# A change to a kernel

A Trainium2 kernel in Tile. Each change is traced through the code before it is run; then its result is given, and at the end why.

## The inputs

From the reference program:

~~~python
kernel_name = 'mk_adj_preln_d2_adj_512_4bbcff'
def setup_inputs(seed: int = 0):
    np.random.seed(seed)
    _w = jnp.asarray
    def _rec_inputs():
        import jax
        import jax.numpy as jnp
        _gk = jax.random.key(seed)
        x = -0.0003929 + 0.9999 * jax.random.normal(jax.random.fold_in(_gk, 1), (128, 128, 512), jnp.float32)
        _w = (1.0 + jnp.arange(128, dtype=jnp.float32)) ** -0.5
        _w = _w / _w.mean()
        _pij = jnp.clip(0.0625 * _w[:, None] * _w[None, :], 0.0, 1.0)
        _a = jax.random.uniform(jax.random.fold_in(_gk, 2), (128, 128)) < _pij
        _a = jnp.logical_or(_a, jnp.eye(128, dtype=bool))
        _af = _a.astype(jnp.float32)
        _af = _af * jax.random.uniform(jax.random.fold_in(_gk, 3), (128, 128), jnp.float32, 0.05, 1)
        adj = _af
        return x, adj
    x, adj = _rec_inputs()
    def _L0_gnn_setup():
        import jax, jax.numpy as jnp
        import numpy as np
        B, N, D, O = (8, 4096, 512, 512)
        key = jax.random.key(seed)
        k1, k2, k3, k4 = jax.random.split(key, 4)
        x = jax.random.normal(k1, (B, N, D), dtype=jnp.float32)
        adj = jax.random.uniform(k2, (N, N), dtype=jnp.float32)
        weight = jax.random.normal(k3, (D, O), dtype=jnp.float32) * 0.02
        bias = jax.random.normal(k4, (O,), dtype=jnp.float32) * 0.02
        return {'x': x, 'adj': adj, 'weight': weight, 'bias': bias}
    _L0_gnn_all = _L0_gnn_setup()
    _L0_gnn_in = {k: v for k, v in _L0_gnn_all.items() if k in ('weight', 'bias', )}
    del _L0_gnn_all
    def _L1_gnn_setup():
        import jax, jax.numpy as jnp
        import numpy as np
        B, N, D, H = (16, 1025, 512, 8)
        LN_EPS = 1e-05
        def _make_mask(key, n):
            n_proto = n - 1
            adj = jax.random.bernoulli(key, 0.03, (n_proto, n_proto)).astype(jnp.float32)
            adj = jnp.clip(adj + adj.T + jnp.eye(n_proto, dtype=jnp.float32), 0.0, 1.0)
            mask = jnp.zeros((n, n), dtype=jnp.float32)
            mask = mask.at[0, :].set(1.0).at[:, 0].set(1.0)
            mask = mask.at[1:, 1:].set(adj)
            return mask
        key = jax.random.key(seed)
        ks = jax.random.split(key, 7)
        s = 1.0 / np.sqrt(D)
        return {'x': jax.random.normal(ks[0], (B, N, D), dtype=jnp.float32), 'w_qkv': jax.random.uniform(ks[1], (D, 3 * D), dtype=jnp.float32, minval=-s, maxval=s), 'w_proj': jax.random.uniform(ks[2], (D, D), dtype=jnp.float32, minval=-s, maxval=s), 'b_proj': jnp.zeros((D,), dtype=jnp.float32), 'ln_gamma': jnp.ones((D,), dtype=jnp.float32), 'ln_beta': jnp.zeros((D,), dtype=jnp.float32), 'attn_mask': _make_mask(ks[3], N)}
    _L1_gnn_all = _L1_gnn_setup()
    _L1_gnn_in = {k: v for k, v in _L1_gnn_all.items() if k in ('w_qkv', 'w_proj', 'b_proj', 'ln_gamma', 'ln_beta', )}
    del _L1_gnn_all
    return {
        "x": x,
        "adj": adj,
        "L0_gnn_weight": _L0_gnn_in["weight"],
        "L0_gnn_bias": _L0_gnn_in["bias"],
        "L1_gnn_w_qkv": _L1_gnn_in["w_qkv"],
        "L1_gnn_w_proj": _L1_gnn_in["w_proj"],
        "L1_gnn_b_proj": _L1_gnn_in["b_proj"],
        "L1_gnn_ln_gamma": _L1_gnn_in["ln_gamma"],
        "L1_gnn_ln_beta": _L1_gnn_in["ln_beta"],
    }
~~~

## The kernel

This version passes the check below.

~~~python
import heapq
from contextlib import ExitStack
import concourse.bass as bass
import concourse.tile as tile
from concourse import mybir
from concourse.masks import make_identity
from concourse._compat import with_exitstack
F32 = mybir.dt.float32
AF = mybir.ActivationFunctionType
ALU = mybir.AluOpType
AX = mybir.AxisListType
P = 128
EPS = 1e-5
MASKED = 1e30
@with_exitstack
def kernel_body(
    ctx: ExitStack,
    tc: tile.TileContext,
    x: bass.AP,
    adj: bass.AP,
    w0: bass.AP,
    b0: bass.AP,
    w_qkv: bass.AP,
    w_proj: bass.AP,
    b_proj: bass.AP,
    gamma: bass.AP,
    beta: bass.AP,
    out: bass.AP,
):
    nc = tc.nc
    B, N, D = x.shape
    H = 8
    HD = D // H
    C = D // P
    G = 4
    Q, R = 4, 32
    assert N == P and HD * 2 == P and B % G == 0
    scale = HD ** -0.5
    const = ctx.enter_context(tc.tile_pool(name="const", bufs=1))
    work = ctx.enter_context(tc.tile_pool(name="work", bufs=2))
    stat = ctx.enter_context(tc.tile_pool(name="stat", bufs=4))
    dram = ctx.enter_context(tc.tile_pool(name="dram", bufs=3, space=bass.MemoryType.DRAM))
    psum = ctx.enter_context(tc.tile_pool(name="psum", bufs=2, space=bass.MemoryType.PSUM))
    ctx.enter_context(tc.manual_schedule())
    X, H0, YT, X1, X1D, H1, H1T, LEFT, QKT, V, S, PT, OT = ({} for _ in range(13))
    def mm_psum(name):
        return psum.tile([P, 512], F32, tag="mm", name=name)
    def load(i):
        X[i] = work.tile([P, D], F32, name="x", bufs=5)
        nc.sync.dma_start(out=X[i], in_=x[i])
    LOAD = 12
    for i in range(2):
        load(i)
    ident = const.tile([P, P], F32)
    make_identity(nc, ident)
    minus_half = const.tile([P, 1], F32)
    nc.vector.memset(minus_half, -0.5)
    adj_sb = const.tile([P, P], F32)
    nc.sync.dma_start(out=adj_sb, in_=adj)
    b0_b = const.tile([P, D], F32)
    nc.sync.dma_start(out=b0_b, in_=b0.partition_broadcast(P))
    w0_sb = const.tile([P, C, D], F32)
    nc.sync.dma_start(out=w0_sb, in_=w0.rearrange("(c p) o -> p c o", p=P))
    wqk_sb = const.tile([P, 7, 2, D], F32)
    wv_sb = const.tile([P, 7, 2, D // 2], F32)
    wp_sb = const.tile([P, C, D], F32)
    bp_b = const.tile([P, D], F32)
    gamma_b = const.tile([P, D], F32)
    beta_b = const.tile([P, D], F32)
    def load_layer1():
        for w, lo in ((wqk_sb, 0), (wv_sb, 2 * D)):
            n = w.shape[3]
            for k, row, col in ((0, 0, 0), (4, 0, 1), (5, 1, 0), (3, 1, 1)):
                nc.sync.dma_start(out=w[:, k], in_=w_qkv[row * 2 * P:(row + 1) * 2 * P, lo + col * n:lo + (col + 1) * n]
                                  .rearrange("(c p) o -> p c o", p=P))
        nc.sync.dma_start(out=wp_sb, in_=w_proj.rearrange("(c p) o -> p c o", p=P))
        for t, src in ((bp_b, b_proj), (gamma_b, gamma), (beta_b, beta)):
            nc.sync.dma_start(out=t, in_=src.partition_broadcast(P))
    def combine_weights():
        for w in (wqk_sb, wv_sb):
            nc.vector.tensor_tensor(w[:, 1], w[:, 4], w[:, 0], op=ALU.subtract)
            nc.vector.tensor_tensor(w[:, 2], w[:, 3], w[:, 1], op=ALU.subtract)
            nc.vector.tensor_tensor(w[:, 4], w[:, 3], w[:, 4], op=ALU.subtract)
            nc.vector.tensor_tensor(w[:, 6], w[:, 5], w[:, 2], op=ALU.subtract)
    adjT = const.tile([P, P], F32)
    pa = mm_psum("pa")
    nc.tensor.transpose(pa[:, :P], adj_sb, ident)
    nc.scalar.copy(adjT, pa[:, :P])
    maskb = const.tile([P, P], F32)
    edge = const.tile([P, P], F32)
    some = const.tile([P, 1], F32)
    nc.vector.tensor_scalar(edge, adj_sb, 0.0, None, op0=ALU.not_equal)
    nc.vector.tensor_reduce(some, edge, AX.X, ALU.max)
    nc.vector.reciprocal(some, some)
    nc.vector.tensor_scalar(some, some, 0.0, None, op0=ALU.mult)
    nc.vector.tensor_scalar(edge, edge, 1.0, MASKED, op0=ALU.subtract, op1=ALU.mult)
    nc.vector.tensor_scalar(maskb, edge, some, None, op0=ALU.add)
    def stats_of(src):
        st = stat.tile([P, nc.vector.BN_STATS_DIM], F32, name="st")
        nc.vector.bn_stats(st, src)
        mv = stat.tile([P, nc.vector.BN_AGGR_DIM], F32, name="mv")
        nc.vector.bn_aggr(mv, st)
        ve = stat.tile([P, 1], F32, name="ve")
        nc.vector.tensor_scalar(ve, mv[:, 1:2], EPS, None, op0=ALU.add)
        rs = stat.tile([P, 1], F32, name="rs")
        nc.gpsimd.tensor_tensor(rs, ve, minus_half, op=ALU.pow)
        return mv[:, 0:1], rs
    def exchange(t, dst, src):
        w = src.shape[2]
        d = dram.tile([P, Q, w], F32, name=f"d{w}")
        nc.sync.dma_start(out=d, in_=src)
        put(t + 3, exchange_back, dst, d)
    def exchange_back(dst, d):
        for q in range(Q):
            nc.sync.dma_start(out=dst[q * R:(q + 1) * R, :, :],
                              in_=d[:, q, :].rearrange("(n r) w -> r n w", n=Q))
    def relu_norm(dst, src, mean, rs):
        shift = stat.tile([P, 1], F32, name="shift")
        nc.vector.tensor_scalar(shift, mean, rs, -1.0, op0=ALU.mult, op1=ALU.mult)
        nc.scalar.activation(dst, src, AF.Relu, bias=shift, scale=rs)
    def norm0(i, t):
        x_ = X[i]
        h0 = H0[i] = work.tile([P, D], F32, name="h0", bufs=2)
        mv, rs = stats_of(x_)
        put(t + 3.5, relu_norm, h0, x_, mv, rs)
        put(t + 5, lambda: nc.gpsimd.tensor_tensor(x_, x_, b0_b, op=ALU.add))
    def mix(i, t):
        p = mm_psum("pmix")
        for c in range(C):
            nc.tensor.matmul(p[:, c * P:(c + 1) * P], lhsT=H0[i][:, c * P:(c + 1) * P], rhs=adjT,
                             start=True, stop=True)
        YT[i] = work.tile([P, C, P], F32, name="yT")
        put(t + 1, lambda: nc.scalar.copy(YT[i].rearrange("p c n -> p (c n)"), p))
        del H0[i]
    def layer0(i, t):
        p = mm_psum("pl0")
        for c in range(C):
            nc.tensor.matmul(p, lhsT=YT[i][:, c, :], rhs=w0_sb[:, c, :], start=(c == 0), stop=(c == C - 1))
        del YT[i]
        put(t + 3.7, norm1, i, t + 3.7, p)
    def norm1(i, t, p):
        X1[i] = work.tile([P, D], F32, name="x1", bufs=3)
        nc.vector.tensor_tensor(X1[i], p, X.pop(i), op=ALU.add)
        put(t + 3.5, norm1_out, i, t + 3.5, *stats_of(X1[i]))
    def norm1_out(i, t, mean, rs):
        h1 = work.tile([P, Q, C, R], F32, name="h1")
        relu_norm(h1.rearrange("p q c r -> p c q r"), X1[i].rearrange("p (c q r) -> p c q r", c=C, q=Q),
                  mean, rs)
        H1[i] = work.tile([P, Q, C * R], F32, name="h1x")
        exchange(t + 1.5, H1[i], h1.rearrange("p q c r -> p q (c r)"))
        nc.gpsimd.tensor_tensor(X1[i], X1[i], beta_b, op=ALU.add)
        X1D[i] = dram.tile([P, D], F32, name="x1d", bufs=14)
        nc.sync.dma_start(out=X1D[i], in_=X1.pop(i))
    def reload(i):
        X1[i] = work.tile([P, D], F32, name="x1b", bufs=2)
        nc.sync.dma_start(out=X1[i], in_=X1D.pop(i))
    def flip(i):
        g, j = divmod(i, G)
        if j == 0:
            H1T[g] = work.tile([P, C, G, P], F32, name="h1T")
        nc.vector.transpose(H1T[g][:, :, j, :].rearrange("p c (q r) -> p q c r", q=Q),
                            H1.pop(i).rearrange("p q (c r) -> p q c r", c=C))
    def left_factors(g):
        h = H1T[g]
        a11, a12, a21, a22 = (h[:, c:c + 2, b:b + 2, :] for b in (0, 2) for c in (0, 2))
        s1, s2, s3, s4 = (work.tile([P, 2, 2, P], F32, name=f"sum{k}", bufs=1) for k in range(4))
        nc.gpsimd.tensor_tensor(s1, a21, a22, op=ALU.add)
        nc.gpsimd.tensor_tensor(s2, s1, a11, op=ALU.subtract)
        nc.gpsimd.tensor_tensor(s4, a12, s2, op=ALU.subtract)
        nc.gpsimd.tensor_tensor(s3, a11, a21, op=ALU.subtract)
        LEFT[g] = (a11, s1, s2, s4, s3, a12, a22)
    def product(g, kind, k, p):
        left = LEFT[g][k]
        for half in range(2):
            for c in range(2):
                if kind == "v":
                    lhsT, rhs = left[:, c, half, :], wv_sb[:, k, c, :]
                else:
                    m = 2 * kind + half
                    lhsT, rhs = wqk_sb[:, k, c, m * P:(m + 1) * P], left[:, c].rearrange("p b n -> p (b n)")
                first = k in (0, 1, 5)
                nc.tensor.matmul(p[:, half, :], lhsT=lhsT, rhs=rhs, start=first and half == 0 and c == 0,
                                 stop=k in (3, 5, 6) and c == 1, skip_group_check=True)
    def chain(g):
        qa, qb = (work.tile([P, 2 * C, 2, P], F32, name="qkT", bufs=3) for _ in range(2))
        QKT[g] = (qa, qb)
        copy = nc.scalar.copy
        def add(c, p):
            nc.vector.tensor_tensor(c, p, c, op=ALU.add)
        for kind in (0, 1, "v"):
            if kind == "v":
                va, vb = (work.tile([P, 2, D], F32, name="v", bufs=3) for _ in range(2))
                V[g] = (va, vb)
                outs = [t[:, :, n * 2 * P:(n + 1) * 2 * P] for t in (va, vb) for n in range(2)]
            else:
                outs = [t[:, n * C + 2 * kind:n * C + 2 * kind + 2].rearrange("p m b n -> p m (b n)")
                        for t in (qa, qb) for n in range(2)]
            c11, c12, c21, c22 = outs
            banks = {}
            for k, (bank, f, c) in enumerate((("cx", copy, c11), ("cy", copy, c22), ("cx", copy, c12), ("cy", add, c12),
                                              ("cx", add, c22), ("cz", add, c11), ("cx", copy, c21))):
                t = yield
                if k in (0, 1, 5):
                    banks[bank] = psum.tile([P, 2, 2 * P], F32, tag=bank, name=bank, bufs=2 if bank == "cx" else 1)
                product(g, kind, k, banks[bank])
                put(t + 2, f, c, banks[bank])
    def scores(i, t):
        g, j = divmod(i, G)
        qk = QKT[g][j // 2]
        ps = [psum.tile([P, C, P], F32, tag="at", name=f"ps{e}") for e in range(2)]
        for c in range(C):
            for e in range(2):
                r = slice(e * HD, (e + 1) * HD)
                nc.tensor.matmul(ps[e][:, c, :], lhsT=qk[r, c, j % 2, :], rhs=qk[r, C + c, j % 2, :],
                                 start=True, stop=True)
        put(t + 1.2, softmax_mask, i, t + 1.2, ps)
    def softmax_mask(i, t, ps):
        s = work.tile([P, 2 * C, P], F32, name="s", bufs=1)
        m4 = maskb.unsqueeze(1).to_broadcast([P, C, P])
        for e in range(2):
            nc.vector.tensor_tensor(s[:, e * C:(e + 1) * C, :], ps[e], m4, op=ALU.add)
        mx = stat.tile([P, H], F32, name="mx")
        nc.vector.tensor_reduce(mx, s, AX.X, ALU.max)
        nc.vector.tensor_scalar(mx, mx, -scale, None, op0=ALU.mult)
        put(t + 3, softmax_exp, i, t + 3, s, mx)
    def softmax_exp(i, t, s, shift):
        e = work.tile([P, Q, H, R], F32, name="e", bufs=1)
        sm = stat.tile([P, H], F32, name="sm")
        def exps(heads):
            for h in heads:
                nc.scalar.activation(e[:, :, h, :], s[:, h, :].rearrange("p (q r) -> p q r", q=Q), AF.Exp,
                                     bias=shift[:, h:h + 1], scale=scale, accum_out=sm[:, h:h + 1])
        exps(range(H // 2))
        put(t + 2, exps, range(H // 2, H))
        put(t + 4.2, softmax_divide, i, t + 4.2, e, sm)
    def softmax_divide(i, t, e, sm):
        nc.vector.reciprocal(sm, sm)
        nc.gpsimd.tensor_tensor(e, e, sm.unsqueeze(1).unsqueeze(3).to_broadcast([P, Q, H, R]), op=ALU.mult)
        S[i] = work.tile([P, Q, H * R], F32, name="sx", bufs=1)
        exchange(t + 2, S[i], e.rearrange("p q h r -> p q (h r)"))
    def flip_probs(i):
        PT[i] = work.tile([P, 2 * C, P], F32, name="pT")
        nc.vector.transpose(PT[i].rearrange("p h (q r) -> p q h r", q=Q),
                            S.pop(i).rearrange("p q (h r) -> p q h r", h=H))
    def attend(i, t):
        v = V[i // G][i % G // 2][:, i % 2, :]
        p = mm_psum("po").rearrange("p (c n) -> p c n", c=C)
        for c in range(C):
            for e in range(2):
                h = (2 * c + e) * HD
                nc.tensor.matmul(p[e * HD:(e + 1) * HD, c, :], lhsT=v[:, h:h + HD],
                                 rhs=PT[i][:, e * C + c, :], start=True, stop=True)
        OT[i] = work.tile([P, C, P], F32, name="oT")
        put(t + 1.2, nc.scalar.copy, OT[i], p)
        del PT[i]
    def project(i, t):
        p = mm_psum("pp")
        for c in range(C):
            nc.tensor.matmul(p, lhsT=OT[i][:, c, :], rhs=wp_sb[:, c, :], start=(c == 0), stop=(c == C - 1))
        del OT[i]
        put(t + 3.7, finish, i, t + 3.7, p)
    def finish(i, t, p):
        o = work.tile([P, D], F32, name="o")
        nc.vector.tensor_tensor(o, p, bp_b, op=ALU.add)
        mean, rs = stats_of(o)
        t_ = work.tile([P, D], F32, name="t", bufs=2)
        nc.vector.scalar_tensor_tensor(t_, o, mean, gamma_b, op0=ALU.subtract, op1=ALU.mult)
        nc.gpsimd.tensor_tensor(o, o, X1.pop(i), op=ALU.add)
        put(t + 8, finish_out, i, t_, rs, o)
    def finish_out(i, t_, rs, o):
        nc.vector.scalar_tensor_tensor(t_, t_, rs, o, op0=ALU.mult, op1=ALU.add)
        nc.sync.dma_start(out=out[i], in_=t_)
    later = []
    def put(t, f, *a):
        heapq.heappush(later, (t, len(seq), f, a))
        seq.append(None)
    seq = []
    SLOT = 19.0
    def at(t, f, i, timed=True):
        if 0 <= i < B:
            put(t, f, i, *((t,) if timed else ()))
    def step(t, c):
        c.send(t)
    for i in range(-LOAD, B + 3):
        t = i * SLOT
        at(t, load, i + LOAD, False)
        if i == 2 - LOAD:
            put(t, load_layer1)
        at(t + 0.5, scores, i)
        at(t + 1, norm0, i + 10)
        at(t + 3, project, i - 2)
        at(t + 4, reload, i - 1, False)
        at(t + 8, mix, i + 9)
        at(t + 9, flip, i + 7, False)
        at(t + 11, layer0, i + 8)
        at(t + 11, flip_probs, i - 1, False)
        at(t + 15.8, attend, i - 1)
    def begin(g, t):
        c = chain(g)
        next(c)
        n = 0
        for j in range(G):
            for at_ in (1.5, 6.5, 9.2, 14.3, 17) + ((18,) if j == G - 1 else ()):
                put(t + j * SLOT + at_, steps, c, t + j * SLOT + at_)
    def steps(c, t):
        try:
            c.send(t)
        except StopIteration:
            pass
    put(-6 * SLOT, combine_weights)
    for g in range(B // G):
        t = ((g - 1) * G + 1) * SLOT
        put(t - 5, left_factors, g)
        put(t + 0.1, begin, g, t)
    while later:
        t, _, f, a = heapq.heappop(later)
        f(*a)
_INS = ["x", "adj", "L0_gnn_weight", "L0_gnn_bias", "L1_gnn_w_qkv", "L1_gnn_w_proj", "L1_gnn_b_proj",
        "L1_gnn_ln_gamma", "L1_gnn_ln_beta"]
_OUTS = [((128, 128, 512), "float32")]
def kernel(**inputs):
    import numpy as _np
    import concourse.bacc as _bacc
    import concourse.tile as _tile
    from concourse import mybir as _mybir
    from concourse.bass_utils import run_bass_kernel_spmd as _run
    nc = _bacc.Bacc("TRN2", target_bir_lowering=False, num_devices=1)
    arrays, args = {}, []
    for name in _INS:
        a = _np.ascontiguousarray(inputs[name])
        arrays[f"in_{name}_dram"] = a
        args.append(nc.dram_tensor(f"in_{name}_dram", a.shape, _mybir.dt.from_np(a.dtype), kind="ExternalInput").ap())
    for i, (shape, dtype) in enumerate(_OUTS):
        dt = _mybir.dt.from_np(_np.dtype(dtype))
        args.append(nc.dram_tensor(f"out_{i}_dram", shape, dt, kind="ExternalOutput").ap())
    with _tile.TileContext(nc) as tc:
        kernel_body(tc, *args)
    r = _run(nc, [arrays], core_ids=[0])
    got = tuple(r.results[0][f"out_{i}_dram"] for i in range(len(_OUTS)))
    return got[0]
~~~

## The check

Each version is built for the chip and then run in the instruction-level simulator with its race detector on. The run must end, and the outputs must be finite and agree with the reference within bounds. A version can fail by a data race, a semaphore race, a deadlock, NaN or inf, wrong values, a read of memory that it has not written, or a refusal by the build. The simulator fills memory that was never written with NaN and refuses most reads of bytes that still belong to an earlier tile. Tile gives a tile its slot at its first write; tiles of one tag take their slots in the order in which the code first writes them, while other ready work may be reordered; a deadlock over slots is found when the kernel is built.

## Change 1, to the kernel above

~~~diff
--- before.py
+++ after.py
@@ -34,67 +34,87 @@
     C = D // P
     G = 4
     Q, R = 4, 32
+    F = D // 2
     assert N == P and HD * 2 == P and B % G == 0
     scale = HD ** -0.5
     const = ctx.enter_context(tc.tile_pool(name="const", bufs=1))
     work = ctx.enter_context(tc.tile_pool(name="work", bufs=2))
-    stat = ctx.enter_context(tc.tile_pool(name="stat", bufs=4))
+    stat = ctx.enter_context(tc.tile_pool(name="stat", bufs=8))
     dram = ctx.enter_context(tc.tile_pool(name="dram", bufs=3, space=bass.MemoryType.DRAM))
-    psum = ctx.enter_context(tc.tile_pool(name="psum", bufs=2, space=bass.MemoryType.PSUM))
+    psum = ctx.enter_context(tc.tile_pool(name="psum", bufs=1, space=bass.MemoryType.PSUM))
     ctx.enter_context(tc.manual_schedule())
-    X, H0, YT, X1, X1D, H1, H1T, LEFT, QKT, V, S, PT, OT = ({} for _ in range(13))
-    def mm_psum(name):
-        return psum.tile([P, 512], F32, tag="mm", name=name)
+    X, H0, YT, X1, X1D, H1, H1T, WQ, QKT, V, S, PT, OT, O, X1B, LEFT0, LEFT1, LEFT2 = ({} for _ in range(18))
     def load(i):
-        X[i] = work.tile([P, D], F32, name="x", bufs=5)
+        X[i] = work.tile([P, D], F32, name="x", bufs=6)
         nc.sync.dma_start(out=X[i], in_=x[i])
-    LOAD = 12
     for i in range(2):
         load(i)
+    adj_sb = const.tile([P, P], F32)
+    nc.sync.dma_start(out=adj_sb, in_=adj)
+    w0_sb = const.tile([P, 7, 2, F], F32)
+    wp_sb = const.tile([P, 7, 2, F], F32)
+    b0_b = const.tile([P, D], F32)
+    bp_b = const.tile([P, D], F32)
+    gamma_b = const.tile([P, D], F32)
+    beta_b = const.tile([P, D], F32)
+    def block(w, row, col):
+        return w[row * F:(row + 1) * F, col:col + F].rearrange("(c p) o -> p c o", p=P)
+    def load_square(w_sb, w):
+        for k, row, col in ((0, 0, 0), (4, 0, F), (5, 1, 0), (3, 1, F)):
+            nc.sync.dma_start(out=w_sb[:, k], in_=block(w, row, col))
+    def broadcast(t, src):
+        nc.sync.dma_start(out=t, in_=src.partition_broadcast(P))
+    def combine(eng, b11, b12, b21, b22, t1, t2, t3, t4):
+        eng.tensor_tensor(t1, b12, b11, op=ALU.subtract)
+        eng.tensor_tensor(t2, b22, t1, op=ALU.subtract)
+        eng.tensor_tensor(t3, b22, b12, op=ALU.subtract)
+        eng.tensor_tensor(t4, b21, t2, op=ALU.subtract)
+    def combine_square(eng, w):
+        combine(eng, w[:, 0], w[:, 4], w[:, 5], w[:, 3], w[:, 1], w[:, 2], w[:, 4], w[:, 6])
+    load_square(w0_sb, w0)
+    for i in range(2, 4):
+        load(i)
+    broadcast(b0_b, b0)
+    KINDS = range(3)
+    def qkv_block(kind, row, col):
+        return block(w_qkv, row, 2 * D + col * F if kind == 2 else col * D + kind * F)
+    SUMS = {(kind, k): dram.tile([P, 2, F], F32, name=f"wt{kind}{k}", bufs=1) for kind in KINDS for k in (1, 2, 4, 6)}
+    def weight_tile(name, **kw):
+        return work.tile([P, 2, F], F32, name=name, **kw)
+    def combine_qkv(eng, kind):
+        b = []
+        for row, col in ((0, 0), (0, 1), (1, 0), (1, 1)):
+            t = weight_tile("wq", bufs=5)
+            nc.sync.dma_start(out=t, in_=qkv_block(kind, row, col))
+            b.append(t)
+        sums = [work.tile([P, D], F32, name=n, bufs=b_).rearrange("p (c o) -> p c o", c=2)
+                for n, b_ in (("o", 3), ("o", 3), ("t", 2), ("t", 2))]
+        combine(eng, *b, *sums)
+        for k, t in zip((1, 2, 4, 6), sums):
+            nc.sync.dma_start(out=SUMS[kind, k], in_=t)
+    def fetch(g, kind, k):
+        t = WQ[g, kind, k] = weight_tile("wq", bufs=5)
+        plain = {0: (0, 0), 3: (1, 1), 5: (1, 0)}
+        nc.sync.dma_start(out=t, in_=qkv_block(kind, *plain[k]) if k in plain else SUMS[kind, k])
     ident = const.tile([P, P], F32)
     make_identity(nc, ident)
     minus_half = const.tile([P, 1], F32)
     nc.vector.memset(minus_half, -0.5)
-    adj_sb = const.tile([P, P], F32)
-    nc.sync.dma_start(out=adj_sb, in_=adj)
-    b0_b = const.tile([P, D], F32)
-    nc.sync.dma_start(out=b0_b, in_=b0.partition_broadcast(P))
-    w0_sb = const.tile([P, C, D], F32)
-    nc.sync.dma_start(out=w0_sb, in_=w0.rearrange("(c p) o -> p c o", p=P))
-    wqk_sb = const.tile([P, 7, 2, D], F32)
-    wv_sb = const.tile([P, 7, 2, D // 2], F32)
-    wp_sb = const.tile([P, C, D], F32)
-    bp_b = const.tile([P, D], F32)
-    gamma_b = const.tile([P, D], F32)
-    beta_b = const.tile([P, D], F32)
-    def load_layer1():
-        for w, lo in ((wqk_sb, 0), (wv_sb, 2 * D)):
-            n = w.shape[3]
-            for k, row, col in ((0, 0, 0), (4, 0, 1), (5, 1, 0), (3, 1, 1)):
-                nc.sync.dma_start(out=w[:, k], in_=w_qkv[row * 2 * P:(row + 1) * 2 * P, lo + col * n:lo + (col + 1) * n]
-                                  .rearrange("(c p) o -> p c o", p=P))
-        nc.sync.dma_start(out=wp_sb, in_=w_proj.rearrange("(c p) o -> p c o", p=P))
-        for t, src in ((bp_b, b_proj), (gamma_b, gamma), (beta_b, beta)):
-            nc.sync.dma_start(out=t, in_=src.partition_broadcast(P))
-    def combine_weights():
-        for w in (wqk_sb, wv_sb):
-            nc.vector.tensor_tensor(w[:, 1], w[:, 4], w[:, 0], op=ALU.subtract)
-            nc.vector.tensor_tensor(w[:, 2], w[:, 3], w[:, 1], op=ALU.subtract)
-            nc.vector.tensor_tensor(w[:, 4], w[:, 3], w[:, 4], op=ALU.subtract)
-            nc.vector.tensor_tensor(w[:, 6], w[:, 5], w[:, 2], op=ALU.subtract)
     adjT = const.tile([P, P], F32)
-    pa = mm_psum("pa")
-    nc.tensor.transpose(pa[:, :P], adj_sb, ident)
-    nc.scalar.copy(adjT, pa[:, :P])
     maskb = const.tile([P, P], F32)
-    edge = const.tile([P, P], F32)
-    some = const.tile([P, 1], F32)
-    nc.vector.tensor_scalar(edge, adj_sb, 0.0, None, op0=ALU.not_equal)
-    nc.vector.tensor_reduce(some, edge, AX.X, ALU.max)
-    nc.vector.reciprocal(some, some)
-    nc.vector.tensor_scalar(some, some, 0.0, None, op0=ALU.mult)
-    nc.vector.tensor_scalar(edge, edge, 1.0, MASKED, op0=ALU.subtract, op1=ALU.mult)
-    nc.vector.tensor_scalar(maskb, edge, some, None, op0=ALU.add)
+    def turn_adj():
+        pa = psum.tile([P, P], F32, tag="at", name="pa", bufs=2)
+        nc.tensor.transpose(pa, adj_sb, ident)
+        nc.scalar.copy(adjT, pa)
+    def make_mask():
+        edge = const.tile([P, P], F32)
+        some = const.tile([P, 1], F32)
+        nc.vector.tensor_scalar(edge, adj_sb, 0.0, None, op0=ALU.not_equal)
+        nc.vector.tensor_reduce(some, edge, AX.X, ALU.max)
+        nc.vector.reciprocal(some, some)
+        nc.vector.tensor_scalar(some, some, 0.0, None, op0=ALU.mult)
+        nc.vector.tensor_scalar(edge, edge, 1.0, MASKED, op0=ALU.subtract, op1=ALU.mult)
+        nc.vector.tensor_scalar(maskb, edge, some, None, op0=ALU.add)
     def stats_of(src):
         st = stat.tile([P, nc.vector.BN_STATS_DIM], F32, name="st")
         nc.vector.bn_stats(st, src)
@@ -105,6 +125,10 @@
         rs = stat.tile([P, 1], F32, name="rs")
         nc.gpsimd.tensor_tensor(rs, ve, minus_half, op=ALU.pow)
         return mv[:, 0:1], rs
+    def relu_norm(dst, src, mean, rs):
+        shift = stat.tile([P, 1], F32, name="shift")
+        nc.vector.tensor_scalar(shift, mean, rs, -1.0, op0=ALU.mult, op1=ALU.mult)
+        nc.scalar.activation(dst, src, AF.Relu, bias=shift, scale=rs)
     def exchange(t, dst, src):
         w = src.shape[2]
         d = dram.tile([P, Q, w], F32, name=f"d{w}")
@@ -114,10 +138,30 @@
         for q in range(Q):
             nc.sync.dma_start(out=dst[q * R:(q + 1) * R, :, :],
                               in_=d[:, q, :].rearrange("(n r) w -> r n w", n=Q))
-    def relu_norm(dst, src, mean, rs):
-        shift = stat.tile([P, 1], F32, name="shift")
-        nc.vector.tensor_scalar(shift, mean, rs, -1.0, op0=ALU.mult, op1=ALU.mult)
-        nc.scalar.activation(dst, src, AF.Relu, bias=shift, scale=rs)
+    def left_factors(a11, a12, a21, a22, name):
+        s1, s2, s3, s4 = (work.tile(list(a11.shape), F32, name=f"{name}{k}", bufs=1) for k in range(4))
+        nc.gpsimd.tensor_tensor(s1, a21, a22, op=ALU.add)
+        nc.gpsimd.tensor_tensor(s2, s1, a11, op=ALU.subtract)
+        nc.gpsimd.tensor_tensor(s4, a12, s2, op=ALU.subtract)
+        nc.gpsimd.tensor_tensor(s3, a11, a21, op=ALU.subtract)
+        return a11, s1, s2, s4, s3, a12, a22
+    PLAN = (("x", "start", 0), ("y", "start", 3), ("x", "start", 1), ("y", "add", 1), ("x", "add", 3),
+            ("z", "add", 0), ("x", "start", 2))
+    def seven(tags, product, start, results, after):
+        banks = {}
+        for k, (b, how, n) in enumerate(PLAN):
+            t = yield
+            first = k in (0, 1, 5)
+            if first:
+                banks[b] = psum.tile([P, 2, F], F32, tag=tags[b], name=f"p{tags[b]}", bufs=2 if b == "z" else 1)
+            product(k, banks[b], first, k in (3, 5, 6))
+            if how == "start":
+                put(t + after, start, n, banks[b])
+            else:
+                put(t + after, add, results[n], banks[b])
+    def add(c, p):
+        nc.vector.tensor_tensor(c, p.rearrange("p a f -> p (a f)")[:, :c.shape[1]] if len(c.shape) == 2 else p, c,
+                                op=ALU.add)
     def norm0(i, t):
         x_ = X[i]
         h0 = H0[i] = work.tile([P, D], F32, name="h0", bufs=2)
@@ -125,22 +169,30 @@
         put(t + 3.5, relu_norm, h0, x_, mv, rs)
         put(t + 5, lambda: nc.gpsimd.tensor_tensor(x_, x_, b0_b, op=ALU.add))
     def mix(i, t):
-        p = mm_psum("pmix")
+        p = psum.tile([P, C, P], F32, tag="at", name="pmix", bufs=2)
         for c in range(C):
-            nc.tensor.matmul(p[:, c * P:(c + 1) * P], lhsT=H0[i][:, c * P:(c + 1) * P], rhs=adjT,
-                             start=True, stop=True)
-        YT[i] = work.tile([P, C, P], F32, name="yT")
-        put(t + 1, lambda: nc.scalar.copy(YT[i].rearrange("p c n -> p (c n)"), p))
+            nc.tensor.matmul(p[:, c, :], lhsT=H0[i][:, c * P:(c + 1) * P], rhs=adjT, start=True, stop=True)
         del H0[i]
-    def layer0(i, t):
-        p = mm_psum("pl0")
-        for c in range(C):
-            nc.tensor.matmul(p, lhsT=YT[i][:, c, :], rhs=w0_sb[:, c, :], start=(c == 0), stop=(c == C - 1))
-        del YT[i]
-        put(t + 3.7, norm1, i, t + 3.7, p)
-    def norm1(i, t, p):
-        X1[i] = work.tile([P, D], F32, name="x1", bufs=3)
-        nc.vector.tensor_tensor(X1[i], p, X.pop(i), op=ALU.add)
+        if i % 2 == 0:
+            YT[i // 2] = work.tile([P, C, 2, P], F32, name="yT")
+        put(t + 1, nc.scalar.copy, YT[i // 2][:, :, i % 2, :], p)
+    def pair_left(j, src, left, name):
+        y = src.pop(j)
+        left[j] = left_factors(y[:, 0:2, 0, :], y[:, 2:4, 0, :], y[:, 0:2, 1, :], y[:, 2:4, 1, :], name)
+    def pair_chain(left, w_sb, tiles, addend):
+        def product(k, p, first, last):
+            for c in range(2):
+                nc.tensor.matmul(p[:, 0, :], lhsT=left[k][:, c, :], rhs=w_sb[:, k, c, :], start=first and c == 0,
+                                 stop=last and c == 1, skip_group_check=True)
+        results = [t[:, n * F:(n + 1) * F] for t in tiles for n in range(2)]
+        def start(n, p):
+            nc.vector.tensor_tensor(results[n], p[:, 0, :], addend[n // 2][:, n % 2 * F:(n % 2 + 1) * F], op=ALU.add)
+        return seven({"x": "d0", "y": "d1", "z": "z"}, product, start, results, 1.0)
+    def layer0(j):
+        for b in (2 * j, 2 * j + 1):
+            X1[b] = work.tile([P, D], F32, name="x1", bufs=3)
+        return pair_chain(LEFT0.pop(j), w0_sb, (X1[2 * j], X1[2 * j + 1]), (X.pop(2 * j), X.pop(2 * j + 1)))
+    def norm1(i, t):
         put(t + 3.5, norm1_out, i, t + 3.5, *stats_of(X1[i]))
     def norm1_out(i, t, mean, rs):
         h1 = work.tile([P, Q, C, R], F32, name="h1")
@@ -149,65 +201,44 @@
         H1[i] = work.tile([P, Q, C * R], F32, name="h1x")
         exchange(t + 1.5, H1[i], h1.rearrange("p q c r -> p q (c r)"))
         nc.gpsimd.tensor_tensor(X1[i], X1[i], beta_b, op=ALU.add)
-        X1D[i] = dram.tile([P, D], F32, name="x1d", bufs=14)
+        X1D[i] = dram.tile([P, D], F32, name="x1d", bufs=16)
         nc.sync.dma_start(out=X1D[i], in_=X1.pop(i))
-    def reload(i):
-        X1[i] = work.tile([P, D], F32, name="x1b", bufs=2)
-        nc.sync.dma_start(out=X1[i], in_=X1D.pop(i))
     def flip(i):
         g, j = divmod(i, G)
         if j == 0:
             H1T[g] = work.tile([P, C, G, P], F32, name="h1T")
         nc.vector.transpose(H1T[g][:, :, j, :].rearrange("p c (q r) -> p q c r", q=Q),
                             H1.pop(i).rearrange("p q (c r) -> p q c r", c=C))
-    def left_factors(g):
-        h = H1T[g]
-        a11, a12, a21, a22 = (h[:, c:c + 2, b:b + 2, :] for b in (0, 2) for c in (0, 2))
-        s1, s2, s3, s4 = (work.tile([P, 2, 2, P], F32, name=f"sum{k}", bufs=1) for k in range(4))
-        nc.gpsimd.tensor_tensor(s1, a21, a22, op=ALU.add)
-        nc.gpsimd.tensor_tensor(s2, s1, a11, op=ALU.subtract)
-        nc.gpsimd.tensor_tensor(s4, a12, s2, op=ALU.subtract)
-        nc.gpsimd.tensor_tensor(s3, a11, a21, op=ALU.subtract)
-        LEFT[g] = (a11, s1, s2, s4, s3, a12, a22)
-    def product(g, kind, k, p):
-        left = LEFT[g][k]
-        for half in range(2):
-            for c in range(2):
-                if kind == "v":
-                    lhsT, rhs = left[:, c, half, :], wv_sb[:, k, c, :]
-                else:
-                    m = 2 * kind + half
-                    lhsT, rhs = wqk_sb[:, k, c, m * P:(m + 1) * P], left[:, c].rearrange("p b n -> p (b n)")
-                first = k in (0, 1, 5)
-                nc.tensor.matmul(p[:, half, :], lhsT=lhsT, rhs=rhs, start=first and half == 0 and c == 0,
-                                 stop=k in (3, 5, 6) and c == 1, skip_group_check=True)
-    def chain(g):
-        qa, qb = (work.tile([P, 2 * C, 2, P], F32, name="qkT", bufs=3) for _ in range(2))
-        QKT[g] = (qa, qb)
-        copy = nc.scalar.copy
-        def add(c, p):
-            nc.vector.tensor_tensor(c, p, c, op=ALU.add)
-        for kind in (0, 1, "v"):
-            if kind == "v":
-                va, vb = (work.tile([P, 2, D], F32, name="v", bufs=3) for _ in range(2))
-                V[g] = (va, vb)
-                outs = [t[:, :, n * 2 * P:(n + 1) * 2 * P] for t in (va, vb) for n in range(2)]
-            else:
-                outs = [t[:, n * C + 2 * kind:n * C + 2 * kind + 2].rearrange("p m b n -> p m (b n)")
-                        for t in (qa, qb) for n in range(2)]
-            c11, c12, c21, c22 = outs
-            banks = {}
-            for k, (bank, f, c) in enumerate((("cx", copy, c11), ("cy", copy, c22), ("cx", copy, c12), ("cy", add, c12),
-                                              ("cx", add, c22), ("cz", add, c11), ("cx", copy, c21))):
-                t = yield
-                if k in (0, 1, 5):
-                    banks[bank] = psum.tile([P, 2, 2 * P], F32, tag=bank, name=bank, bufs=2 if bank == "cx" else 1)
-                product(g, kind, k, banks[bank])
-                put(t + 2, f, c, banks[bank])
+    def group_left(g):
+        h = H1T.pop(g)
+        LEFT1[g] = left_factors(h[:, 0:2, 0:2, :], h[:, 2:4, 0:2, :], h[:, 0:2, 2:4, :], h[:, 2:4, 2:4, :], "hsum")
+    def qkv(g, kind):
+        if kind == 0:
+            QKT[g] = [work.tile([P, 2 * C, 2, P], F32, name="qkT", bufs=3) for _ in range(2)]
+        if kind == 2:
+            V[g] = [work.tile([P, 2, D], F32, name="v", bufs=3) for _ in range(2)]
+            results = [t[:, :, n * F:(n + 1) * F] for t in V[g] for n in range(2)]
+        else:
+            results = [t[:, n * C + 2 * kind:n * C + 2 * kind + 2].rearrange("p m b n -> p m (b n)")
+                       for t in QKT[g] for n in range(2)]
+        def product(k, p, first, last):
+            left, w = LEFT1[g][k], WQ.pop((g, kind, k))
+            for half in range(2):
+                for c in range(2):
+                    if kind == 2:
+                        lhsT, rhs = left[:, c, half, :], w[:, c, :]
+                    else:
+                        lhsT, rhs = w[:, c, half * P:(half + 1) * P], left[:, c].rearrange("p b n -> p (b n)")
+                    nc.tensor.matmul(p[:, half, :], lhsT=lhsT, rhs=rhs, start=first and half == 0 and c == 0,
+                                     stop=last and c == 1, skip_group_check=True)
+        def start(n, p):
+            nc.scalar.copy(results[n], p)
+        odd = (3 * g + kind) % 2
+        return seven({"x": f"c{odd}", "y": f"c{1 - odd}", "z": "z"}, product, start, results, 1.9)
     def scores(i, t):
         g, j = divmod(i, G)
         qk = QKT[g][j // 2]
-        ps = [psum.tile([P, C, P], F32, tag="at", name=f"ps{e}") for e in range(2)]
+        ps = [psum.tile([P, C, P], F32, tag="at", name=f"ps{e}", bufs=2) for e in range(2)]
         for c in range(C):
             for e in range(2):
                 r = slice(e * HD, (e + 1) * HD)
@@ -239,79 +270,110 @@
         S[i] = work.tile([P, Q, H * R], F32, name="sx", bufs=1)
         exchange(t + 2, S[i], e.rearrange("p q h r -> p q (h r)"))
     def flip_probs(i):
-        PT[i] = work.tile([P, 2 * C, P], F32, name="pT")
+        PT[i] = work.tile([P, 2 * C, P], F32, name="pT", bufs=1)
         nc.vector.transpose(PT[i].rearrange("p h (q r) -> p q h r", q=Q),
                             S.pop(i).rearrange("p q (h r) -> p q h r", h=H))
     def attend(i, t):
         v = V[i // G][i % G // 2][:, i % 2, :]
-        p = mm_psum("po").rearrange("p (c n) -> p c n", c=C)
+        p = psum.tile([P, C, P], F32, tag="at", name="po", bufs=2)
         for c in range(C):
             for e in range(2):
                 h = (2 * c + e) * HD
                 nc.tensor.matmul(p[e * HD:(e + 1) * HD, c, :], lhsT=v[:, h:h + HD],
                                  rhs=PT[i][:, e * C + c, :], start=True, stop=True)
-        OT[i] = work.tile([P, C, P], F32, name="oT")
-        put(t + 1.2, nc.scalar.copy, OT[i], p)
         del PT[i]
-    def project(i, t):
-        p = mm_psum("pp")
-        for c in range(C):
-            nc.tensor.matmul(p, lhsT=OT[i][:, c, :], rhs=wp_sb[:, c, :], start=(c == 0), stop=(c == C - 1))
-        del OT[i]
-        put(t + 3.7, finish, i, t + 3.7, p)
-    def finish(i, t, p):
-        o = work.tile([P, D], F32, name="o")
-        nc.vector.tensor_tensor(o, p, bp_b, op=ALU.add)
+        if i % 2 == 0:
+            OT[i // 2] = work.tile([P, C, 2, P], F32, name="oT")
+        put(t + 1.2, nc.scalar.copy, OT[i // 2][:, :, i % 2, :], p)
+    def project(j):
+        for b in (2 * j, 2 * j + 1):
+            O[b] = work.tile([P, D], F32, name="o", bufs=3)
+        return pair_chain(LEFT2.pop(j), wp_sb, (O[2 * j], O[2 * j + 1]), (bp_b, bp_b))
+    def reload(i):
+        X1B[i] = work.tile([P, D], F32, name="x1b", bufs=2)
+        nc.sync.dma_start(out=X1B[i], in_=X1D.pop(i))
+    def finish(i, t):
+        o = O.pop(i)
         mean, rs = stats_of(o)
         t_ = work.tile([P, D], F32, name="t", bufs=2)
         nc.vector.scalar_tensor_tensor(t_, o, mean, gamma_b, op0=ALU.subtract, op1=ALU.mult)
-        nc.gpsimd.tensor_tensor(o, o, X1.pop(i), op=ALU.add)
-        put(t + 8, finish_out, i, t_, rs, o)
+        nc.gpsimd.tensor_tensor(o, o, X1B.pop(i), op=ALU.add)
+        put(t + 6, finish_out, i, t_, rs, o)
     def finish_out(i, t_, rs, o):
         nc.vector.scalar_tensor_tensor(t_, t_, rs, o, op0=ALU.mult, op1=ALU.add)
         nc.sync.dma_start(out=out[i], in_=t_)
-    later = []
+    SLOT, FILL, DRAIN = 18.2, 7.0, 10.0
+    BEGIN, END = -3, B - 3
+    later, count = [], [0]
     def put(t, f, *a):
-        heapq.heappush(later, (t, len(seq), f, a))
-        seq.append(None)
-    seq = []
-    SLOT = 19.0
-    def at(t, f, i, timed=True):
-        if 0 <= i < B:
-            put(t, f, i, *((t,) if timed else ()))
-    def step(t, c):
-        c.send(t)
-    for i in range(-LOAD, B + 3):
-        t = i * SLOT
-        at(t, load, i + LOAD, False)
-        if i == 2 - LOAD:
-            put(t, load_layer1)
-        at(t + 0.5, scores, i)
-        at(t + 1, norm0, i + 10)
-        at(t + 3, project, i - 2)
-        at(t + 4, reload, i - 1, False)
-        at(t + 8, mix, i + 9)
-        at(t + 9, flip, i + 7, False)
-        at(t + 11, layer0, i + 8)
-        at(t + 11, flip_probs, i - 1, False)
-        at(t + 15.8, attend, i - 1)
-    def begin(g, t):
-        c = chain(g)
-        next(c)
-        n = 0
-        for j in range(G):
-            for at_ in (1.5, 6.5, 9.2, 14.3, 17) + ((18,) if j == G - 1 else ()):
-                put(t + j * SLOT + at_, steps, c, t + j * SLOT + at_)
-    def steps(c, t):
-        try:
-            c.send(t)
-        except StopIteration:
-            pass
-    put(-6 * SLOT, combine_weights)
+        count[0] += 1
+        heapq.heappush(later, (t, count[0], f, a))
+    def when(i, part):
+        n = SLOT if BEGIN <= i < END else FILL if i < BEGIN else DRAIN
+        s = (i * SLOT if BEGIN <= i <= END else BEGIN * SLOT + (i - BEGIN) * FILL if i < BEGIN
+             else END * SLOT + (i - END) * DRAIN)
+        return s + part * n
+    def at(i, part, f, n, top=B, timed=True):
+        if 0 <= n < top:
+            t = when(i, part)
+            put(t, f, n, *((t,) if timed else ()))
+    def run(make, times):
+        c = []
+        def step(t, k):
+            if k == 0:
+                c.append(make())
+                next(c[0])
+            try:
+                c[0].send(t)
+            except StopIteration:
+                pass
+        for k, t in enumerate(times):
+            put(t, step, t, k)
+    PAIR = (0.155, 0.30, 0.40, 0.54, 0.685, 0.79, 0.935)
+    for i in range(-11, B + 4):
+        at(i, 0.0, load, i + 13, timed=False)
+        at(i, 0.0, scores, i)
+        at(i, 0.35, mix, i + 10)
+        at(i, 0.45, flip_probs, i - 1, timed=False)
+        at(i, 0.52, norm0, i + 11)
+        at(i, 0.735, attend, i - 1)
+        if i % 2 == 0:
+            j = (i + 8) // 2
+            if 0 <= j < B // 2:
+                put(when(i - 1, 0.5), pair_left, j, YT, LEFT0, "ysum")
+                run(lambda j=j: layer0(j), [when(i, p) for p in PAIR])
+                at(i, 0.97, norm1, 2 * j)
+                at(i + 1, 0.3, norm1, 2 * j + 1)
+            for b in (i + 6, i + 7):
+                at(i, 0.57 + 0.05 * (b % 2), flip, b, timed=False)
+        else:
+            j = (i - 3) // 2
+            if 0 <= j < B // 2:
+                put(when(i - 1, 0.85), pair_left, j, OT, LEFT2, "osum")
+                run(lambda j=j: project(j), [when(i, p) for p in PAIR])
+                at(i, 0.5, reload, 2 * j, timed=False)
+                at(i, 0.8, reload, 2 * j + 1, timed=False)
+                at(i, 0.97, finish, 2 * j)
+                at(i + 1, 0.3, finish, 2 * j + 1)
+    steps = []
     for g in range(B // G):
-        t = ((g - 1) * G + 1) * SLOT
-        put(t - 5, left_factors, g)
-        put(t + 0.1, begin, g, t)
+        i = g * G - 3
+        put(when(i - 1, 0.72), group_left, g)
+        times = [when(i + n, p) for n in range(G) for p in (0.06, 0.205, 0.445, 0.59, 0.84) + ((0.97,) if n == 3 else ())]
+        for kind in KINDS:
+            run(lambda g=g, kind=kind: qkv(g, kind), times[7 * kind:7 * kind + 7])
+        steps += [(t, g, n // 7, n % 7) for n, t in enumerate(times)]
+    for n, (t, *a) in enumerate(steps):
+        put(steps[n - 4][0] + 0.1 if n >= 4 else t - 10, fetch, *a)
+    put(when(-11, 0.3), combine_square, nc.vector, w0_sb)
+    put(when(-10, 0.2), turn_adj)
+    put(when(-9, 0.9), make_mask)
+    for kind in KINDS:
+        put(when(-9 + kind, 0.1), combine_qkv, nc.gpsimd if kind else nc.vector, kind)
+    put(when(-6, 0.5), load_square, wp_sb, w_proj)
+    for t, src in ((beta_b, beta), (bp_b, b_proj), (gamma_b, gamma)):
+        put(when(-8, 0.5), broadcast, t, src)
+    put(when(-3, 0.5), combine_square, nc.gpsimd, wp_sb)
     while later:
         t, _, f, a = heapq.heappop(later)
         f(*a)
~~~

### Trace

1. The diff, hunk by hunk.
 - Pools: stat goes to 8 buffers and psum to a default of 1. `mm_psum` and tags mm/cx/cy/cz go; tags d0, d1, c0, c1 (1 each), z (2) and at (2) replace them.
 - Weights: w0 and w_proj become seven-block tiles `[P,7,2,F]`. qkv blocks stream through `wq` (5 slots), with sums in DRAM `SUMS`.
 - `turn_adj` and `make_mask` become scheduled functions.
 - `seven`, `PLAN` and `pair_chain` run the seven-product scheme for layer0, qkv and project.
 - yT and oT become pair tiles `[P,C,2,P]`; x, x1 and o become 6, 3 and 3 slots; pT becomes 1; x1d becomes 16.
 - The schedule uses `when(i, part)` with slot widths 18.2, 7.0 (fill) and 10.0 (drain).

2. Space. A `[P,2,F]` PSUM tile is 2·256·4 = 2048 bytes, one bank. Banks: d0 1, d1 1, c0 1, c1 1, z 2, at 2, which is 8, exactly what the Trainium skill gives per partition. SBUF: const about 39 KiB, work about 154 KiB, stat about 2 KiB. That is about 195 KiB against about 208 KiB usable in the skill's SBUF page, so it fits.

3. Is the algebra kept? `combine` gives t1=b12−b11, t2=b22−t1, t3=b22−b12, t4=b21−t2, the former four subtractions. In `combine_square` t3 overwrites `w[:, 4]` after t1 has read it, and t4 does not read b12. `PLAN` repeats the old (bank, function, target) list. For a pair, a11 and a12 are the two feature halves of the even batch and a21 and a22 those of the odd, so results 0..3 are the halves of the two output tiles. `qkv_block` with column `col * D + kind * F` matches the old m = 2·kind+half. This closes.

4. Is each bank read before the next product adds to it? Pair x products sit at .155, .40, .685 and .935, with reads at +1.0. The smallest gap is .245·7 = 1.7 in fill, above 1.0. The y products at .30 and .54 also keep .24·7 = 1.68. qkv reads come at +1.9, and same-bank products are at least .385·18.2 = 7 apart. All qkv groups lie in slots −3..124, width 18.2. c0 and c1 swap roles by (3g+kind)%2, so a new kind's k=0 takes the bank the old y left at k=3. Closed.

5. x slots. Four loads come first; then i=−11 and −10 load batches 2 and 3 again through `i + 13`. The first copies of 2 and 3 have no reader and are released after their DMAs. At i=−9 the live tiles are 0, 1 and the second 2 and 3, so free slots exist for 4 and 5. Later, batch b's slot is wanted at i=b−7; its last read is in i=b−8 (b even) or b−9 (odd, spilling at most .545 into the next fill slot). The free-pool description of slot allocation closes this, with slight doubt over a rotating order.

6. wq slots. The three `combine_qkv` calls take four tiles each at i=−9, −8 and −7, before the first fetch at −63.5. Fetch n≥4 is issued 0.1 after step n−4, so at most four tiles await use among five slots. n=3 goes at −53.86 and n=4 at −53.41, in order. `SUMS` is stored before any fetch. Closed.

7. hsum has one buffer: does `group_left(g+1)` at slot 4g, .72 cut into group g? Group g's remaining steps at .84 and .97 are k=5 and k=6, which use a12 and a22 in h1T. The last sum, k=4, goes at .59. Closed.

8. The input side of the pairs in fill: `mix` at .35·7 = 2.45 puts its copy at 3.45; `pair_left(j, YT…)` is at .5·7 = 3.50. The copy comes first by 0.05. In a main slot it is 7.37 against 9.10. Closed, though tightly.

9. h1 in fill: an odd batch has norm1 at 2.1 in slot b−8, and `exchange_back` at +8 = 10.1. Its flip is at 7+4.34 = 11.34. An even batch has 14.79 against 17.99. Closed.

10. The output side of the pairs. `attend(b)` runs at (b+1, .735) and queues `put(t + 1.2, nc.scalar.copy, OT[i // 2][:, :, i % 2, :], p)`. `put(when(i - 1, 0.85), pair_left, j, OT, LEFT2, "osum")` reads both halves. Does the odd half's copy always come earlier? Main slot: .735·18.2+1.2 = 14.577 against 15.47, yes. First pair: attend(1) in slot 2, the same numbers, yes.

11. Now the last pairs. END is 125, so slots from 125 are 10 wide. For j=62, project is at i=127 and `pair_left` at slot 126. attend(125) runs in slot 126 at 2275+10+7.35 = 2292.35, its copy is queued for 2293.55, and `pair_left` is queued for 2285+8.5 = 2293.50. The heap pops the smaller time, so `pair_left` is traced before the copy. j=63 repeats it in slot 128: 2313.50 against 2313.55.

12. What does that early read meet? OT[62] has had only half 0 written, by attend(124)'s copy in slot 125. `left_factors` takes `y[:, 0:2, 1, :]` and `y[:, 2:4, 1, :]` as a21 and a22, and its first instruction is `nc.gpsimd.tensor_tensor(s1, a21, a22, op=ALU.add)`. No line wrote those bytes under this tile. Dependencies follow traced order, so Tile sees the later copy as a write after that read and orders it after. With two oT slots, the bytes still belong to an earlier pair, j=60. The finding is certain on every schedule.

13. Remaining drain checks. Softmax: `exchange_back` is at 1.2+3+4.2+2+3 = 13.4 and flip_probs at 14.5. The last pair add for the even output is at 7.9+1.0 = 8.9, before finish at 9.7. o slots: the odd tile's finish_out is at 19.0 and the next pair's first write is after 21.5. All close.

14. Forecast. The algebra, banks and main-phase order hold, and the x-slot doubt of step 5 is only a remote route to a deadlock. Step 11's order is fixed by numbers: in drain slots 126 and 128 the gap .115·10 = 1.15 is less than 1.2, so `pair_left` reads the odd half of oT before it is written. The expected failure is a refused read of another tile's bytes.

Verdict before the run: it reads memory that it has not written, or goes out of bounds (chance of passing: 4 in 100).

### Result

The version read memory that it had not written, or went out of bounds.

~~~text
RuntimeError: Attempt to read data for sbuf tensor oT_23369 (id: 5166) accessed memory that's potentially conflicting with
  - oT_22936 (line 286, id: 5090)
~~~

## Trying a fix

Steps 11 and 12 found this fault: oT_23369 is the late pair whose odd half `pair_left` reads before its copy, and oT_22936 is likely the earlier pair in that slot. A repair must trace the read after 7.35 + 1.2 = 8.55 in a drain slot.

~~~diff
--- before.py
+++ after.py
@@ -350,5 +350,5 @@
             j = (i - 3) // 2
             if 0 <= j < B // 2:
-                put(when(i - 1, 0.85), pair_left, j, OT, LEFT2, "osum")
+                put(when(i - 1, 0.9), pair_left, j, OT, LEFT2, "osum")
                 run(lambda j=j: project(j), [when(i, p) for p in PAIR])
                 at(i, 0.5, reload, 2 * j, timed=False)
~~~

In drain slots the sums are now traced at 9.0, after the copy at 8.55; in main slots at 16.38 against 14.577. `project` first needs them at .155 of the next slot, so they still come first. The fill-side pair keeps 3.45 against 3.50. No tile or slot count changes. The remaining risk is a later fault in the last slots or wrong values, which the refused read would have hidden. Chance of passing: 90 in 100.

The patched version passed the check.

The patched version passes, so with `pair_left` at 0.9 no refused read remains. It was not run on a chip. The patch cures the fault, with a margin of 0.45 in a drain slot. It gives up some lead, .255 of a slot instead of .305 before `project`. The fill line for `YT` still rests on 0.05 and would fail in slots narrower than about 6.67; it holds here.

## Why change 1 failed

The rule comes from the code: instructions are traced in `heapq` order, so a smaller time is traced first. The `pair_left` offset scales with the slot width, while the copy trails `attend` by a fixed 1.2, so their order can turn as slots narrow. The kernel before the change had no paired `oT`: `project` came in the slot after `attend`, with `SLOT` 19.0 throughout.

On a chip. The outputs of the last pairs would likely be wrong too (not run): Tile orders accesses by traced order, so the sums would take stale data.

The trace in hindsight. The forecast was right. Step 11 decided it, and its numbers recount. Step 12 gave the right consequence.

Step 4 is false in "at least .385·18.2 = 7 apart". From k=6 of one group's last kind (.97) to k=1 of the next group (1.205) the bank is the same, and the gap is .235·18.2 = 4.28. From .84 to 1.205 it is 6.64. Both exceed 1.9, so its conclusion holds.

Step 5 left a doubt about rotating `x` slots; the patched version keeps those lines and passes, which settles it for the build. Step 1 is loose where it says that `x1` becomes 3 slots: it had `bufs=3` before the change too. No second fault showed.

To carry over. When a schedule mixes offsets scaled by a slot width with fixed delays, compare each producer and consumer at every width used, the narrow fill and drain slots included.
